# A change to a kernel

A Trainium2 kernel in raw Bass for eight cores. Each change is traced through the code before it is run; then its result is given, and at the end why.

## The inputs

From the reference program:

~~~python
kernel_name = 'mk_xattn_seq_d4_seqx_r4_b9c2e9'
~~~

The reference program's inputs, by name, type and shape, before any split over the cores:

~~~text
x: float32 [8, 256, 256]
ctx_768: float32 [8, 77, 192]
mask_BxS2_if1: int32 [8, 77]
L0_xattn_ln1_g: float32 [256]
L0_xattn_ln1_b: float32 [256]
L0_xattn_ln2_g: float32 [256]
L0_xattn_ln2_b: float32 [256]
L0_xattn_ln3_g: float32 [256]
L0_xattn_ln3_b: float32 [256]
L0_xattn_sa_wq: float32 [256, 1024]
L0_xattn_sa_wk: float32 [256, 1024]
L0_xattn_sa_wv: float32 [256, 1024]
L0_xattn_sa_wo: float32 [1024, 256]
L0_xattn_sa_bo: float32 [256]
L0_xattn_ca_wq: float32 [256, 1024]
L0_xattn_ca_wk: float32 [192, 1024]
L0_xattn_ca_wv: float32 [192, 1024]
L0_xattn_ca_wo: float32 [1024, 256]
L0_xattn_ca_bo: float32 [256]
L0_xattn_ff_w1: float32 [256, 2048]
L0_xattn_ff_b1: float32 [2048]
L0_xattn_ff_w2: float32 [1024, 256]
L0_xattn_ff_b2: float32 [256]
L1_xattn_wq1: float32 [1024, 256]
L1_xattn_wk1: float32 [1024, 256]
L1_xattn_wv1: float32 [1024, 256]
L1_xattn_wo1: float32 [256, 1024]
L1_xattn_bo1: float32 [256]
L1_xattn_wq2: float32 [1024, 256]
L1_xattn_wk2: float32 [1024, 192]
L1_xattn_wv2: float32 [1024, 192]
L1_xattn_wo2: float32 [256, 1024]
L1_xattn_bo2: float32 [256]
L1_xattn_w_geglu: float32 [2048, 256]
L1_xattn_b_geglu: float32 [2048]
L1_xattn_w_ffout: float32 [256, 1024]
L1_xattn_b_ffout: float32 [256]
L1_xattn_ln1_g: float32 [256]
L1_xattn_ln1_b: float32 [256]
L1_xattn_ln2_g: float32 [256]
L1_xattn_ln2_b: float32 [256]
L1_xattn_ln3_g: float32 [256]
L1_xattn_ln3_b: float32 [256]
L2_xattn_Wq: float32 [256, 2048]
L2_xattn_Wk: float32 [192, 2048]
L2_xattn_Wv: float32 [192, 2048]
L2_xattn_Wo: float32 [2048, 256]
L2_xattn_gamma: float32 [256]
L2_xattn_beta: float32 [256]
L3_xattn_ln1_g: float32 [256]
L3_xattn_ln1_b: float32 [256]
L3_xattn_ln2_g: float32 [256]
L3_xattn_ln2_b: float32 [256]
L3_xattn_ln3_g: float32 [256]
L3_xattn_ln3_b: float32 [256]
L3_xattn_Wq1: float32 [256, 1024]
L3_xattn_Wk1: float32 [256, 1024]
L3_xattn_Wv1: float32 [256, 1024]
L3_xattn_Wo1: float32 [1024, 256]
L3_xattn_bo1: float32 [256]
L3_xattn_Wq2: float32 [256, 1024]
L3_xattn_Wk2: float32 [192, 1024]
L3_xattn_Wv2: float32 [192, 1024]
L3_xattn_Wo2: float32 [1024, 256]
L3_xattn_bo2: float32 [256]
L3_xattn_Wff1: float32 [256, 2048]
L3_xattn_bff1: float32 [2048]
L3_xattn_Wff2: float32 [1024, 256]
L3_xattn_bff2: float32 [256]
~~~

## The kernel

This version passes the check below. Parts that the changes do not touch are left out, as marked.

~~~python
import numpy as np
import concourse.bass as bass
from concourse import mybir
F32 = mybir.dt.float32
F32R = mybir.dt.float32r
I32 = mybir.dt.int32
ALU = mybir.AluOpType
ACT = mybir.ActivationFunctionType
AX = mybir.AxisListType
P = 128
NCORES = 8
SEQ, DM = 256, 256
NKEY, DCTX = 77, 192
KEYP = NKEY + 1
HEADS, DH = 16, 64
DATT = HEADS * DH
SCALE = DH ** -0.5
PAIRS = HEADS // 2
DFF = 4 * DM
FFT = DFF // P
MHEADS, MDH = 8, 256
MPAIRS = MHEADS // 2
MSCALE = MDH ** -0.5
JT = SEQ // P
KT = DM // P
CROWS, CT = 96, DCTX // 96
CHUNK = 1024
NSLOT = 12
NSTAGE = 5
NWHOLE = 6
EPS = 1e-5
MASKED = 2.0 ** 127
BLOCKS = 3
PHASES = [("self", 0), ("cross", 0), ("ff", 0), ("self", 1), ("cross", 1), ("ff", 1), ("masked", 0),
          ("self", 2), ("cross", 2), ("ff", 2)]
MASKED_PHASE = 6
WARM_PRODUCTS = 5
IDLE_PRODUCTS = {8: 13, 9: 13}
EARLY_CONTEXT = MASKED_PHASE + 2
FOLD_AFTER = {1: 0, 2: 1, 4: 2, 5: 3}
FOLD_NAMES = ("MK", "MQ", "MV", "MO")
CHUNKS_OF = {
    "self": ["QK0", "V0", "QK1", "V1", "O0", "QK2", "QK3", "O1"],
    "cross": ["Q0", "O0", "Q1", "O1"],
    "ff": ["GA0", "GA1", "D0", "GA2", "GA3", "D1"],
    "masked": [],
}
CONTEXT = ["K0", "V0", "K1", "V1"]
SPLIT_NAMES = [(_g, _n) for _g, (_kind, _) in enumerate(PHASES) for _n in CHUNKS_OF[_kind]]
WHOLE_NAMES = []
# ... lines 51 to 55 left out
WHOLE_AFTER = {11: 1, 12: 1, 13: 1, 14: 1, 15: 1, 16: 1, 20: 1, 22: 2, 23: 1, 25: 1, 26: 3, 31: 4, 39: 3, 40: 1, 44: 3, 48: 3}
STREAM = []
# ... lines 58 to 61 left out
INDEX = {key: i for i, key in enumerate(STREAM)}
NCHUNKS = len(STREAM)
WHOLE = [INDEX[key] for key in WHOLE_NAMES]
SPLIT = [INDEX[key] for key in SPLIT_NAMES]
NTH = {i: n for part in (WHOLE, SPLIT) for n, i in enumerate(part)}
BY_VECTOR = SPLIT[0:3]
BY_POOL = SPLIT[3:]
BY_SCALAR = SPLIT[0:5]
SPLIT_BY = [13, 20, 25, 35, 40, 45, 48, 54, 54, 54]
def rows_of(i):
    g, name = STREAM[i]
    return CROWS if name[:2] in ("MK", "MV") or (PHASES[g][0] == "cross" and name[0] in "KV") else P
def build(nc, x_in, w_in, ctx_in, mask_in, ln_in, ffb_in, bias_in, mln_in, out):
    def sem(name):
        return nc.alloc_semaphore(name)
    def sb(name, shape, dtype=F32):
        return nc.alloc_sbuf_tensor(name, shape, dtype)
    def ps(name):
        return nc.alloc_psum_tensor(name, [P, 512], F32)
    X = sb("X", [P, JT, DM])
    W = sb("W", [P, NSLOT, 2, CHUNK], F32R)
# ... lines 83 to 98 left out
    qkh, qkl = sb("qkh", [P, 2, 512], F32R), sb("qkl", [P, 2, 512], F32R)
    qkT = sb("qkT", [P, 2, 512])
    V = sb("V", [P, JT, HEADS, DH])
# ... lines 102 to 106 left out
    sums, rsum = sb("sums", [P, 2, 4]), sb("rsum", [P, 2, 4])
    oTh, oTl = sb("oTh", [P, 2, SEQ], F32R), sb("oTl", [P, 2, SEQ], F32R)
    ctx = sb("ctx", [CROWS, CT, KEYP])
    maskint = sb("maskint", [1, NKEY], I32)
    mask32 = sb("mask32", [1, 2, KEYP])
    maskrow = sb("maskrow", [1, 2, KEYP], F32R)
    ones32, ones = sb("ones32", [1, P]), sb("ones", [1, P], F32R)
    warm = sb("warm", [P, 2])
    bankS = [ps("S0"), ps("S1")]
    bankT = [ps("T0"), ps("T1")]
    bankQ, bankO, bankM, bankA = ps("Q"), ps("O_ps"), ps("M"), ps("A")
    accum = bankA[:, :].rearrange("p (j d) -> p j d", j=JT)
    scorebank = [bankS[0], bankS[1], bankQ, bankO]
    headbank = [bankS[0], bankS[1], bankM]
    foldbank = {"cross": [bankS[0], bankT[0], bankS[0], bankS[1]], "ff": [bankO, bankQ, bankS[0], bankA],
                "last": [bankO, bankQ, bankT[0], bankA]}
    valuebank = [bankT[0], bankT[1], bankO, bankA]
    gatebank, upbank = [bankT[0], bankT[1], bankQ], [bankS[0], bankS[1], bankM]
    maskedbank = [bankM, bankT[1]]
    keybank = [bankQ, bankO]
    qkbank = [bankQ, bankM]
    x_loaded = [sem("x_loaded0"), sem("x_loaded1")]
    ln_loaded, ctx_loaded, ffb_loaded, mask_loaded, mln_loaded = [
        sem(n) for n in ("ln_loaded", "ctx_loaded", "ffb_loaded", "mask_loaded", "mln_loaded")]
    consts_made, mask_ready, warm_made = sem("consts_made"), sem("mask_ready"), sem("warm_made")
# ... lines 132 to 140 left out
    x_done, xb_done = sem("x_done"), sem("xb_done")
# ... lines 142 to 146 left out
    fold_ready, fold_done = sem("fold_ready"), sem("fold_done")
    S = {}
# ... lines 149 to 156 left out
        S[kind] = {n: sem(f"{kind}_{n}") for n in names.split()}
    went_on = {nc.gpsimd.engine: sem("pool_went_on"), nc.vector.engine: sem("dve_went_on")}
    def after(eng, semaphore, count):
        if count > 0:
            eng.wait_ge(semaphore, count)
    def hold(eng, semaphore, count):
        eng.wait_ge(semaphore, count)
        eng.sem_inc(went_on[eng.engine], 1)
    def norms(g):
        return sum(PHASES[i][0] != "masked" for i in range(g + 1))
# ... lines 167 to 179 left out
    def split_of(i):
        return (vector_split, 2 * BY_VECTOR.index(i) + 2) if i in BY_VECTOR else (pool_split, BY_POOL.index(i) + 1)
    def high(i):
        return W[0:rows_of(i), NTH[i] % NSLOT, 0, :]
    def low(i):
        return W[0:rows_of(i), NTH[i] % NSLOT, 1, :]
    def staged(i):
        return stage[0:rows_of(i), NTH[i] % NSTAGE, :]
    def stage_arrival(i):
        return stage_loaded[NTH[i] % NSTAGE], 16 * (NTH[i] // NSTAGE + 1)
    def whole(i):
        return W32[0:rows_of(i), NTH[i] % NWHOLE, :]
    def arrive(pe, g, name):
        i = INDEX[g, name]
        if i in WHOLE:
            pe.wait_ge(whole_loaded[NTH[i] % NWHOLE], 16 * (NTH[i] // NWHOLE + 1))
        else:
            pe.wait_ge(*split_of(i))
    def w_tile(g, name, lo, n):
        i = INDEX[g, name]
        return high(i)[:, lo:lo + n], low(i)[:, lo:lo + n]
    def whole_tile(g, name, lo, n):
        return whole(INDEX[g, name])[:, lo:lo + n]
    def product(o, lhs, rhs, start, stop, **kw):
        nc.tensor.matmul(o, lhs[0], rhs[0], start=start, stop=False, **kw)
        nc.tensor.matmul(o, lhs[0], rhs[1], start=False, stop=False, **kw)
        return nc.tensor.matmul(o, lhs[1], rhs[0], start=False, stop=stop, **kw)
    def product_early(pe, terms, late, high_there, low_there, starts=(0,), between=lambda: None):
        low_passes = []
        for n, (o, lhs, rhs, _) in enumerate(terms):
            if n < len(high_there):
                pe.wait_ge(*high_there[n])
            nc.tensor.matmul(o, lhs[0], rhs[0], start=(n in starts), stop=False, skip_group_check=True)
            nc.tensor.matmul(o, *((lhs[1], rhs[0]) if late else (lhs[0], rhs[1])), start=False, stop=False,
                             skip_group_check=True)
        between()
        for n, (o, lhs, rhs, last) in enumerate(terms):
            if n < len(low_there):
                pe.wait_ge(*low_there[n])
            low_passes.append(nc.tensor.matmul(o, *((lhs[0], rhs[1]) if late else (lhs[1], rhs[0])), start=False,
                                               stop=last, skip_group_check=True))
        return low_passes
    hT = [(hTh[:, k, :], hTl[:, k, :]) for k in range(KT)]
    def hT_there(g):
        return [[(hTh_by_act, norms(g)), (hTh_by_dve, norms(g))],
                [(hT_ready, KT * (norms(g) - 1) + k + 1) for k in range(KT)]]
    def hT_tokens(j):
        return [(hTh[:, k, j * P:(j + 1) * P], hTl[:, k, j * P:(j + 1) * P]) for k in range(KT)]
    def turnbank(g):
        return {"self": (bankM, bankS[1]), "cross": (bankT[0], bankT[1]), "ff": (bankM, bankQ),
                "masked": (bankM, bankT[1])}[PHASES[g][0]]
    def pe_turn_x(pe, g):
        masked = PHASES[g][0] == "masked"
        for _ in range(IDLE_PRODUCTS.get(g, 0)):
            nc.tensor.matmul(bankM[:, 0:P], ident[:, :], ident[:, :], start=True, stop=True)
        source = X if masked else xhat
        for k in range(KT):
            for j in range(JT):
                if k == 0:
                    if masked:
                        pe.wait_ge(x_done, JT * (g - 1) + j + 1)
                    else:
                        pe.wait_ge((xhat_ready, xhat_by_act)[j], norms(g))
                if k == 1 and g + 1 == EARLY_CONTEXT:
                    pe.wait_ge(S["cross"]["v_copied"], 2 * PHASES[EARLY_CONTEXT][1] + 1)
                t = nc.tensor.transpose(turnbank(g)[k][:, j * P:(j + 1) * P], source[:, j, k * P:(k + 1) * P],
                                        ident[:, :])
                if j == JT - 1:
                    t.then_inc(xT_ready, 1)
    def weigh_pair(pe, s, p, bank, heads, keys, values, there, at=0):
        for k, v in enumerate(values):
            for hh in range(2):
                if k == 0 and hh < len(there):
                    pe.wait_ge(*there[hh])
                m = nc.tensor.matmul(bank[hh * DH:(hh + 1) * DH, at:at + SEQ], v[:, 2 * p + hh, :],
                                     probT[0:keys, heads[hh][0], heads[hh][1] + k * SEQ:heads[hh][1] + (k + 1) * SEQ],
                                     start=(k == 0), stop=(k == len(values) - 1), skip_group_check=True)
        m.then_inc(s["o_ready"], 1)
    def o_project(pe, s, g, r, p):
        if p % 4 == 0:
            arrive(pe, g, f"O{p // 4}")
        if p == 0:
            after(pe, x_done, JT * g)
        rhs = w_tile(g, f"O{p // 4}", (p % 4) * DM, DM)
        terms = [(accum[:, j, :], [o[:, p % 2, j * P:(j + 1) * P] for o in (oTh, oTl)], rhs, p == PAIRS - 1)
                 for j in range(JT)]
        product_early(pe, terms, 0, [(s["o_high"], PAIRS * r + p + 1)], [(s["o_split"], PAIRS * r + p + 1)],
                      starts=(0,) if p == 0 else ())[-1].then_inc(s["o_step"], 1)
    def pe_self(pe, g):
        s, r = S["self"], PHASES[g][1]
        def qk(p):
            if p % 2 == 0 and INDEX[g, f"QK{p // 2}"] != BY_SCALAR[0]:
                arrive(pe, g, f"QK{p // 2}")
            if p > 0:
                pe.wait_ge(s["qk_split"], PAIRS * r + p)
            if p == 0:
                after(pe, fold_done, folded_before(g) - 1)
                if g + 1 == EARLY_CONTEXT:
                    pe.wait_ge(S["cross"]["k_copied"], 2 * r + 1)
            terms = [(bankQ[:, half * SEQ:(half + 1) * SEQ],
                      w_tile(g, f"QK{p // 2}", half * 512 + k * 256 + (p % 2) * P, P), hT[k], k == KT - 1)
                     for k in range(KT) for half in range(2)]
            if p == 0 and g == 0:
                for n, (q, h) in enumerate(((0, 0), (0, 1), (1, 0))):
                    for k in range(KT):
                        for half in range(2):
                            o, lhs, rhs, _ = terms[2 * k + half]
                            if n == 0 and k == 0:
                                pe.wait_ge(scalar_high, half + 1)
                            if n < 2 and half == 0:
                                pe.wait_ge(*hT_there(g)[n][k])
                            if n == 2 and k == 0:
                                pe.wait_ge(vector_split, half + 1)
                            m = nc.tensor.matmul(o, lhs[q], rhs[h], start=(n == 0 and k == 0 and half == 0),
                                                 stop=(n == 2 and k == KT - 1), skip_group_check=True)
                m.then_inc(s["qk_ready"], 1)
                return
            there = [[signal for signal in part for half in range(2)] for part in hT_there(g)] if p == 0 else ((), ())
            product_early(pe, terms, 1, *there)[-1].then_inc(s["qk_ready"], 1)
        def values(n):
            half, j = n // 2, n % 2
            if n == 0 and g == 0:
                pe.wait_ge(scalar_high, 2 * BY_SCALAR.index(INDEX[g, "V0"]) + 2)
                w = [w_tile(g, "V0", k * 512, 512) for k in range(KT)]
                for m, (h, q) in enumerate(((0, 0), (1, 0), (0, 1))):
                    for j in range(JT):
                        for k in range(KT):
                            if m == 2 and j == 0 and k == 0:
                                arrive(pe, g, "V0")
                            v = nc.tensor.matmul(valuebank[j][:, :], hT_tokens(j)[k][h], w[k][q], start=(m == 0 and k == 0),
                                                 stop=(m == 2 and k == KT - 1), skip_group_check=True)
                        if m == 2:
                            v.then_inc(s["v_ready"], 1)
                return
            if n == 1 and g == 0:
                return
            if j == 0:
                arrive(pe, g, f"V{half}")
            if n == 2 and g + 1 == EARLY_CONTEXT:
                pe.wait_ge(S["cross"]["k_copied"], 2 * r + 2)
            if n == 3:
                after(pe, fold_done, folded_before(g))
            for k in range(KT):
                m = product(valuebank[n][:, :], hT_tokens(j)[k], w_tile(g, f"V{half}", k * 512, 512),
                            start=(k == 0), stop=(k == KT - 1))
            m.then_inc(s["v_ready"], 1)
        def scores(p):
            pe.wait_ge(s["qk_high"], PAIRS * r + p + 1)
            if p == 0:
                after(pe, fold_done, folded_before(g))
                if g + 1 == EARLY_CONTEXT:
                    pe.wait_ge(S["cross"]["v_copied"], 2 * r + 2)
            else:
                pe.wait_ge(s["p_norm"], HEADS * r + 2 * p - 1)
            u = p % 2
            halves_ = [slice(0, DH), slice(DH, 2 * DH)]
            for n, (q, k) in enumerate(((qkh, qkh), (qkl, qkh), (qkh, qkl))):
                if n == 1:
                    pe.wait_ge(s["qk_split"], PAIRS * r + p + 1)
                for j in range(JT):
                    for hh, i in enumerate(halves_):
                        m = nc.tensor.matmul(headbank[(2 * p + hh) % 3][:, j * SEQ:(j + 1) * SEQ],
                                             q[i, u, j * P:(j + 1) * P], k[i, u, SEQ:2 * SEQ],
                                             start=(n == 0 and j == 0), stop=(n == 2), skip_group_check=True)
            m.then_inc(s["s_ready"], 1)
        def turn(h):
            pe.wait_ge(s["p_norm"], HEADS * r + h + 1)
            if h < 2:
                pe.wait_ge(s[("v_by_act", "v_by_dve")[h]], 2 * r + 1)
            else:
                pe.wait_ge(s[("pT_by_act", "pT_by_dve")[h % 2]], PAIRS * r + h // 2)
            for k in range(JT):
                for j in range(JT):
                    t = nc.tensor.transpose(bankT[h % 2][:, k * SEQ + j * P:k * SEQ + (j + 1) * P],
                                            prob[:, h % 2, j * SEQ + k * P:j * SEQ + (k + 1) * P],
                                            ident[:, :])
            t.then_inc(s["pT_ready"], 1)
        def weigh(p):
            after(pe, s["o_split"], PAIRS * r + p)
            if p == 0:
                pe.wait_ge(s["v_by_act"], 2 * r + 2)
                pe.wait_ge(s["v_by_dve"], 2 * r + 2)
            there = [(s[n], PAIRS * r + p + 1) for n in ("pT_by_act", "pT_by_dve")]
            weigh_pair(pe, s, p, bankO, [(0, 0), (1, 0)], P, [V[:, j, :, :] for j in range(JT)], there)
# ... lines 364 to 369 left out
        values(3)
        for p in range(PAIRS):
            if p + 1 < PAIRS:
                scores(p + 1)
            turn(2 * p)
            if p == PAIRS - 1:
                o_project(pe, s, g, r, PAIRS - 3)
            turn(2 * p + 1)
            if p + 2 < PAIRS:
                qk(p + 2)
            elif p + 2 == PAIRS and g + 1 != EARLY_CONTEXT:
                cross_keys(pe, g + 1, 0)
            if p >= 1 and p != PAIRS - 2:
                o_project(pe, s, g, r, p - 1)
            weigh(p)
        if g + 1 != EARLY_CONTEXT:
            cross_values(pe, g + 1, 0, (0,))
        o_project(pe, s, g, r, PAIRS - 1)
        if g + 1 != EARLY_CONTEXT:
            cross_values(pe, g + 1, 0, (1, 2, 3))
            cross_keys(pe, g + 1, 1)
        if g + 1 in FOLD_AFTER:
            fold_unit(pe, g + 1, 0, (0,))
        pe_turn_x(pe, g + 1)
        if g + 1 in FOLD_AFTER:
            fold_unit(pe, g + 1, 0, (1,))
    def cross_keys(pe, g, half):
        s, r = S["cross"], PHASES[g][1]
        arrive(pe, g, f"K{half}")
        if r == 0 and half == 0:
            pe.wait_ge(ctx_loaded, 16)
            pe.wait_ge(ctx_padded, 1)
        for i in range(4):
            for c in range(CT):
                m = nc.tensor.matmul(keybank[half][:, i * KEYP:(i + 1) * KEYP],
                                     whole_tile(g, f"K{half}", c * 512 + i * P, P), ctx[:, c, :],
                                     start=(c == 0), stop=(c == CT - 1))
        m.then_inc(s["k_ready"], 1)
    def cross_valuebank(g, half):
        return bankS[1] if half == 0 else bankS[0] if g == EARLY_CONTEXT else bankA
    def cross_values(pe, g, half, quarters=range(4)):
        s, r = S["cross"], PHASES[g][1]
        if 0 in quarters:
            arrive(pe, g, f"V{half}")
        for q in quarters:
            n, c = q // CT * SEQ, q % CT
            m = nc.tensor.matmul(cross_valuebank(g, half)[0:NKEY, n:n + SEQ], ctx[:, c, 0:NKEY],
                                 whole_tile(g, f"V{half}", c * 512 + n, SEQ), start=(c == 0), stop=(c == CT - 1))
        if 3 in quarters:
            m.then_inc(s["v_ready"], 1)
    def pe_cross(pe, g):
        s, r = S["cross"], PHASES[g][1]
        def query(p):
            if p % 4 == 0:
                arrive(pe, g, f"Q{p // 4}")
            after(pe, s["q_copied"], PAIRS * r + p - 1)
            terms = [(query_bank(p), w_tile(g, f"Q{p // 4}", k * 512 + (p % 4) * P, P), hT[k], k == KT - 1)
                     for k in range(KT)]
            low = product_early(pe, terms, 1, *(hT_there(g) if p == 0 else ((), ())))
            low[-1].then_inc(s["q_ready"], 1)
        def scores(p):
            if p in (0, PAIRS // 2):
                pe.wait_ge(s["k_copied"], 2 * r + 1 + p // (PAIRS // 2))
            if p >= 2:
                pe.wait_ge(s["p_norm"], PAIRS * r + p - 1)
            if p == 0 and g in FOLD_AFTER:
                pe.wait_ge(fold_done, folded_before(g) + 1)
            if p == 1:
                pe.wait_ge(s["v_copied"], 2 * r + 1)
            u = p % 2
            pe.wait_ge(s["q_copied"], PAIRS * r + p + 1)
            for j in range(JT):
                m = nc.tensor.matmul(bankS[u][:, j * 2 * KEYP:(j + 1) * 2 * KEYP], qkT[:, u, j * P:(j + 1) * P],
                                     kT[:, p, :, :].rearrange("p e c -> p (e c)"), start=True, stop=True)
            m.then_inc(s["s_ready"], 1)
        def turn(p):
            pe.wait_ge(s["p_norm"], PAIRS * r + p + 1)
            if p >= 2:
                pe.wait_ge(s["pT_copied"], PAIRS * r + p - 1)
            turn_quad(p % 2, bankT[p % 2]).then_inc(s["pT_ready"], 1)
        def weigh(p):
            after(pe, s["o_split"], PAIRS * r + p - p % 2)
            if p == 0:
                pe.wait_ge(s["v_copied"], 2 * r + 2)
                pe.wait_ge(s["k_copied"], 2 * r + 2)
            weigh_pair(pe, s, p, bankM if p == PAIRS - 1 else bankO, [(p % 2, 0), (p % 2, SEQ)], NKEY, [Vc[:, :, :]],
                       [(s["pT_copied"], PAIRS * r + p + 1)], 0 if p == PAIRS - 1 else p % 2 * SEQ)
        query(0)
        query(1)
        scores(0)
        query(2)
        scores(1)
        if g != EARLY_CONTEXT:
            pe.wait_ge(x_done, JT * g)
            cross_values(pe, g, 1)
        query(3)
        for a in range(0, PAIRS, 2):
            for p in (a, a + 1):
                if p + 2 < PAIRS:
                    scores(p + 2)
                turn(p)
# ... lines 471 to 484 left out
        pe_fold(pe, g)
    def query_bank(p):
        return qkbank[p % 2][:, 0:SEQ]
    def turn_quad(u, bank):
        for j in range(JT):
            for hh in range(2):
                i, o = 2 * j + hh, quad_of(j, hh)
                t = nc.tensor.transpose(bank[0:NKEY, o * P:(o + 1) * P], prob[:, u, i * NKEY:(i + 1) * NKEY], ident[:, :])
        return t
    def folded_before(g):
        return MPAIRS * sum(i < g for i in FOLD_AFTER)
    def fold_bank(g, u):
        return foldbank["last" if g + 1 == MASKED_PHASE else PHASES[g][0]][u]
    def fold_unit(pe, g, u, parts=(0, 1)):
# ... lines 499 to 502 left out
        bank = fold_bank(g, u)
        if bank is bankA:
            pe.wait_ge(x_done, JT * (g + 1))
        if stage_ > 0 and stage_ != 2:
            pe.wait_ge(fold_done, MPAIRS * (stage_ - 1) + u + 1)
        if stage_ in (0, 2):
            for i in range(4):
# ... lines 510 to 529 left out
    def pe_fold(pe, g):
        ahead = MPAIRS - 2 if g + 1 == MASKED_PHASE else MPAIRS - 1
        if g in FOLD_AFTER:
            for u in range(1, ahead):
                fold_unit(pe, g, u)
        if g + 1 < len(PHASES):
            pe_turn_x(pe, g + 1)
        if g in FOLD_AFTER:
            for u in range(ahead, MPAIRS):
                fold_unit(pe, g, u)
    def pe_ff(pe, g):
        s, r = S["ff"], PHASES[g][1]
        def up(i):
            if i % 2 == 0:
                arrive(pe, g, f"GA{i // 2}")
            after(pe, s["f_split"], FFT * r + i - 2)
            if i < 2:
                after(pe, fold_done, folded_before(g) - 1 + i)
            terms = [(bank[i % 3][:, 0:SEQ], w_tile(g, f"GA{i // 2}", half * 512 + k * 256 + (i % 2) * P, P), hT[k],
                      k == KT - 1) for half, bank in enumerate((gatebank, upbank)) for k in range(KT)]
            if i == 0:
                there = [[signal for signal in part for half in range(2)] for part in hT_there(g)]
                low = product_early(pe, [terms[half * KT + k] for k in range(KT) for half in range(2)], 1, *there,
                                    starts=(0, 1))
                low[-2].then_inc(s["g_ready"], 1)
            else:
                low = product_early(pe, terms[:KT], 1, (), ()) + product_early(pe, terms[KT:], 1, (), ())
                low[KT - 1].then_inc(s["g_ready"], 1)
            low[-1].then_inc(s["a_ready"], 1)
        def down(i):
            if i % 4 == 0:
                arrive(pe, g, f"D{i // 4}")
            if i == 0:
                after(pe, x_done, JT * g)
            rhs = w_tile(g, f"D{i // 4}", (i % 4) * DM, DM)
            terms = [(accum[:, j, :], [f[:, i % 2, j * P:(j + 1) * P] for f in (qkh, qkl)], rhs, i == FFT - 1)
                     for j in range(JT)]
            product_early(pe, terms, 0, [(s["f_high"], FFT * r + i + 1)], [(s["f_split"], FFT * r + i + 1)],
                          starts=(0,) if i == 0 else ())[-1].then_inc(s["f_step"], 1)
        up(0)
        up(1)
        for i in range(2, FFT):
            up(i)
            down(i - 2)
        if g in FOLD_AFTER:
            fold_unit(pe, g, 0)
        down(FFT - 2)
        down(FFT - 1)
        pe_fold(pe, g)
    def pe_masked(pe, g):
        s = S["masked"]
        def scores(u):
            if u == 0:
                pe.wait_ge(fold_done, MPAIRS * 2)
            for j in range(JT):
                o = scorebank[u][:, j * 2 * KEYP:(j + 1) * 2 * KEYP]
                for k in range(KT):
                    if u == 0 and j == 0:
                        pe.wait_ge((xT_by_act, xT_by_dve)[k], 1)
                    m = nc.tensor.matmul(o, xT[:, k, j * P:(j + 1) * P],
                                         mkT[:, 4 * u + 2 * k:4 * u + 2 * k + 2, :].rearrange("p i c -> p (i c)"),
                                         start=False, stop=(k == KT - 1), skip_group_check=True)
            m.then_inc(s["s_ready"], 1)
        def turn(u):
            pe.wait_ge(s["p_norm"], u + 1)
            if u == 1:
                pe.wait_ge(xT_by_dve, 1)
            after(pe, s["pT_copied"], u - 1)
            turn_quad(u % 2, maskedbank[u % 2]).then_inc(s["pT_ready"], 1)
        def weigh(u):
            if u == 0:
                pe.wait_ge(fold_done, MPAIRS * 4)
            pe.wait_ge(s["pT_copied"], u + 1)
            for j in range(JT):
                for hh in range(2):
                    i = quad_of(j, hh)
                    m = nc.tensor.matmul(accum[:, j, :], probT[0:NKEY, u % 2, i * P:(i + 1) * P],
                                         mv_[0:NKEY, (2 * u + hh) * MDH:(2 * u + hh + 1) * MDH],
                                         start=(u == 0 and j == 0 and hh == 0), stop=(u == MPAIRS - 1 and hh == 1),
                                         skip_group_check=True)
            m.then_inc(s["o_step"], 1)
        def mask(u):
            if u == 0:
                pe.wait_ge(mask_ready, 3)
            if u == 2:
                pe.wait_ge(fold_done, MPAIRS * 3 + 2)
            for j in range(JT):
                nc.tensor.matmul(scorebank[u][:, j * 2 * KEYP:(j + 1) * 2 * KEYP], ones[:, :],
                                 maskrow[:, :, :].rearrange("p e c -> p (e c)"), start=(j == 0), stop=False,
                                 skip_group_check=True)
        for u in range(MPAIRS):
            mask(u)
        scores(0)
        scores(1)
        scores(2)
        for u in range(MPAIRS):
            turn(u)
            if u + 3 < MPAIRS:
                scores(u + 3)
            if u >= 1:
                weigh(u - 1)
        weigh(MPAIRS - 1)
        cross_keys(pe, EARLY_CONTEXT, 0)
        cross_values(pe, EARLY_CONTEXT, 0)
        cross_keys(pe, EARLY_CONTEXT, 1)
        cross_values(pe, EARLY_CONTEXT, 1, (0, 1))
        pe_turn_x(pe, g + 1)
        cross_values(pe, EARLY_CONTEXT, 1, (2, 3))
    def copy(o, i):
        return nc.scalar.activation(o, i, ACT.Copy)
    def act_split(act, i, halves_=range(2)):
        for half in halves_:
            if half == 0:
                act.wait_ge(*stage_arrival(i))
            part = slice(half * CHUNK // 2, (half + 1) * CHUNK // 2)
            copy(high(i)[:, part], staged(i)[:, part]).then_inc(scalar_high, 1)
    def act_xhat(act, g):
        act.wait_ge(xhat_centred, norms(g))
        act.wait_ge(rstd_ready, g + 1)
        nc.scalar.activation(xhat[:, 1, :], xhat[:, 1, :], ACT.Copy, scale=rstd[:, 1:2]).then_inc(xhat_by_act, 1)
    def act_hT_high(act, g):
        n = norms(g)
        act.wait_ge(xT_ready, KT * g + 1)
        gain, offset = gain_of(g, 0)
        nc.scalar.activation(hTh[:, 0, :], turnbank(g)[0][:, 0:SEQ], ACT.Identity, scale=gain, bias=offset)\
            .then_inc(hTh_by_act, 1)
        act.wait_ge(hTh_by_dve, n)
        gain, offset = gain_of(g, 1)
        nc.scalar.activation(turnbank(g)[1][:, 0:SEQ], turnbank(g)[1][:, 0:SEQ], ACT.Identity, scale=gain, bias=offset)\
            .then_inc(hT32_by_act, 1)
    def act_x_copy(act, g):
        act.wait_ge(xT_ready, KT * g + 1)
        copy(xT[:, 0, :], turnbank(g)[0][:, 0:SEQ]).then_inc(xT_by_act, 1)
    def act_o_high(act, s, r, p, bank=bankO):
        act.wait_ge(s["o_ready"], PAIRS * r + p + 1)
        after(act, s["o_step"], PAIRS * r + p - 1)
        copy(oTh[:, p % 2, :], bank[:, 0:SEQ]).then_inc(s["o_high"], 1)
    def act_bias(act, g):
        n = norms(g) + 1
        if PHASES[g][0] != "masked" and n < norms(len(PHASES) - 1):
            after(act, xb_done, n - 1)
            act.dma_start(bias[:, n % 2, :], bias_in[n:n + 1, :].partition_broadcast(P)).then_inc(bias_loaded[n % 2], 16)
    def act_k_copy(act, r, half):
        s = S["cross"]
        if half == 0:
            act.wait_ge(keys_zeroed, 1)
        act.wait_ge(s["k_ready"], 2 * r + half + 1)
        for e in range(2):
            i = copy(*key_columns(half, e))
        i.then_inc(s["k_copied"], 1)
    def act_cross_v(act, g, half):
        s, r = S["cross"], PHASES[g][1]
        act.wait_ge(s["v_ready"], 2 * r + half + 1)
        copy(Vc[:, 8 * half:8 * half + 8, :], bank_pairs(cross_valuebank(g, half), NKEY)).then_inc(s["v_copied"], 1)
    def act_self(act, g):
        s, r = S["self"], PHASES[g][1]
        c = S["cross"]
        def qk_high(p):
            act.wait_ge(s["qk_ready"], PAIRS * r + p + 1)
            after(act, s["s_ready"], PAIRS * r + p - 1)
            nc.scalar.activation(qkh[:, p % 2, 0:SEQ], bankQ[:, 0:SEQ], ACT.Copy, scale=SCALE)
            copy(qkh[:, p % 2, SEQ:512], bankQ[:, SEQ:512]).then_inc(s["qk_high"], 1)
        def v_copy(n):
            half, j = n // 2, n % 2
            act.wait_ge(s["v_ready"], 4 * r + n + 1)
            copy(value_columns(P, j, half), bank_pairs(valuebank[n], P)).then_inc(s["v_by_act"], 1)
        def exps(h):
            act.wait_ge(s["max_ready"], HEADS * r + h + 1)
            u, hh = h // 2 % 2, h % 2
            bank = headbank[h % 3]
            for j in range(JT):
                e = nc.scalar.activation(bank[:, j * SEQ:(j + 1) * SEQ],
                                         bank[:, j * SEQ:(j + 1) * SEQ], ACT.Exp,
                                         bias=negmax[:, hh, j:j + 1], accum_out=sums[:, u, 2 * hh + j:2 * hh + j + 1])
            e.then_inc(s["exp_done"], 1)
        def pT_copy(h):
            act.wait_ge(s["pT_ready"], HEADS * r + h + 1)
            after(act, s["o_ready"], PAIRS * r + h // 2)
            copy(probT[:, h % 2, :], bankT[h % 2][:, :]).then_inc(s["pT_by_act"], 1)
        qk_high(0)
        if g == 0:
# ... lines 711 to 740 left out
    def value_columns(keys, j, half):
        return V[0:keys, j, 8 * half:8 * half + 8, :]
    def bank_pairs(bank, keys):
        return bank[0:keys, :].rearrange("p (i d) -> p i d", i=8)
    def key_columns(half, e):
        rows_ = slice(e * DH, (e + 1) * DH)
        return (kT[rows_, half * 4:(half + 1) * 4, e, :],
                keybank[half][rows_, 0:4 * KEYP].rearrange("p (i c) -> p i c", i=4))
    def act_cross(act, g):
        s, r = S["cross"], PHASES[g][1]
        def q_copy(p):
            act.wait_ge(s["q_ready"], PAIRS * r + p + 1)
            after(act, s["s_ready"], PAIRS * r + p - 1)
            nc.scalar.activation(qkT[:, p % 2, 0:SEQ], query_bank(p), ACT.Copy, scale=SCALE)\
                .then_inc(s["q_copied"], 1)
        def exps(p):
            act.wait_ge(s["max_ready"], PAIRS * r + p + 1)
            for j in range(JT):
                e = exp_tiles(p % 2, bankS[p % 2], j)
            e.then_inc(s["exp_done"], 1)
        def group_high(a):
            act.wait_ge(s["o_ready"], PAIRS * r + a + 2)
            after(act, s["o_step"], PAIRS * r + a)
            copy(oTh[:, :, :].rearrange("p u t -> p (u t)"), bankO[:, :]).then_inc(s["o_high"], 2)
        q_copy(0)
        q_copy(1)
# ... lines 767 to 781 left out
        def last_high():
            act_o_high(act, s, r, PAIRS - 2)
            act_o_high(act, s, r, PAIRS - 1, bankM)
        act_fold(act, g, last_high, ACT.Gelu)
        act_bias(act, g)
    def exp_tiles(u, bank, j):
        for hh in range(2):
            i = 2 * j + hh
            scores = bank[:, i * KEYP:i * KEYP + NKEY]
            e = nc.scalar.activation(scores, scores, ACT.Exp, bias=negmax[:, u, i:i + 1], accum_out=sums[:, u, i:i + 1])
        return e
    def quad_of(j, hh):
        return 2 * hh + j
    def act_fold_copy(act, g, u):
        stage_ = FOLD_AFTER[g]
        act.wait_ge(fold_ready, MPAIRS * stage_ + u + 1)
        source = fold_bank(g, u)
        if stage_ == 3:
            i = copy(mv_[:, 512 * u:512 * (u + 1)], source[0:KEYP, :])
        else:
            i = nc.scalar.activation((mkT if stage_ == 1 else foldT)[:, 4 * u:4 * u + 4, :],
                                     source[:, 0:4 * KEYP].rearrange("p (i c) -> p i c", i=4), ACT.Copy,
                                     scale=MSCALE if stage_ == 1 else 1.0)
        i.then_inc(fold_done, 1)
    def act_fold(act, g, before_last=lambda: None, table=None):
        def load_table():
            if table is not None:
                nc.scalar.activation(warm[:, 1:2], warm[:, 0:1], table)
        def fold_copy(u):
            act_fold_copy(act, g, u)
# ... lines 812 to 826 left out
    def act_ff(act, g):
# ... lines 828 to 830 left out
        def gelu(i):
            act.wait_ge(s["g_ready"], FFT * r + i + 1)
            after(act, s["f_ready"], FFT * r + i - 1)
            nc.scalar.activation(prob[:, i % 2, 0:SEQ], gatebank[i % 3][:, 0:SEQ], ACT.Gelu,
                                 bias=ffb[:, r, FFT + i:FFT + i + 1]).then_inc(s["gelu_done"], 1)
        def f_high(i):
            act.wait_ge(s["f_ready"], FFT * r + i + 1)
            after(act, s["f_step"], FFT * r + i - 1)
            copy(qkh[:, i % 2, 0:SEQ], upbank[i % 3][:, 0:SEQ]).then_inc(s["f_high"], 1)
        for i in range(FFT):
            gelu(i)
# ... lines 842 to 846 left out
        def exps(u):
            act.wait_ge(s["max_ready"], u + 1)
            for j in range(JT):
                e = exp_tiles(u % 2, scorebank[u], j)
            e.then_inc(s["exp_done"], 1)
# ... lines 852 to 859 left out
    def minus(o, a, high_):
        return nc.vector.tensor_tensor(o, a, high_.bitcast(F32), ALU.subtract)
    def dve_split(dve, i, halves_=range(2)):
        for half in halves_:
            dve.wait_ge(scalar_high, 2 * BY_SCALAR.index(i) + half + 1)
            part = slice(half * CHUNK // 2, (half + 1) * CHUNK // 2)
            minus(low(i)[:, part], staged(i)[:, part], high(i)[:, part]).then_inc(vector_split, 1)
    def dve_stats(dve, n, written):
        for j in range(JT):
            hold(dve, *written(j))
            nc.vector.bn_stats(bnst[:, j, 0:6], X[:, j, :]).then_inc(bn_ready, 1)
        for j in range(JT):
            hold(dve, bn_ready, JT * n + j + 1)
            nc.vector.bn_aggr(mv[:, j, :], bnst[:, j, :]).then_inc(ln_stats, 1)
        dve.wait_ge(ln_stats, JT * (n + 1))
    def dve_xhat(dve, g):
        nc.vector.tensor_scalar(xhat[:, 1, :], X[:, 1, :], mv[:, 1, 0:1], None, ALU.subtract).then_inc(xhat_centred, 1)
        dve.wait_ge(rstd_ready, g + 1)
        nc.vector.tensor_scalar(xhat[:, 0, :], X[:, 0, :], mv[:, 0, 0:1], rstd[:, 0:1],
                                ALU.subtract, ALU.mult).then_inc(xhat_ready, 1)
    def gain_of(g, k):
        kind, blk = PHASES[g]
        row = blk * 3 + ("self", "cross", "ff").index(kind)
        return lnT[:, 0, row, k:k + 1], lnT[:, 1, row, k:k + 1]
    def gain_of(g, k):
        kind, blk = PHASES[g]
        row = blk * 3 + ("self", "cross", "ff").index(kind)
        return lnT[:, 0, row, k:k + 1], lnT[:, 1, row, k:k + 1]
    def dve_hT_low(dve, g):
        n = norms(g)
        first, second = [bank[:, 0:SEQ] for bank in turnbank(g)]
        dve.wait_ge(xT_ready, KT * (g + 1))
        nc.vector.tensor_scalar(hTh[:, 1, :], second, *gain_of(g, 1), ALU.mult, ALU.add).then_inc(hTh_by_dve, 1)
        dve.wait_ge(hTh_by_act, n)
        nc.vector.tensor_scalar(first, first, *gain_of(g, 0), ALU.mult, ALU.add).then_inc(hT32_by_dve, 1)
        hold(dve, hT32_by_dve, n)
        minus(hTl[:, 0, :], first, hTh[:, 0, :]).then_inc(hT_ready, 1)
        dve.wait_ge(hT32_by_act, n)
        minus(hTl[:, 1, :], second, hTh[:, 1, :]).then_inc(hT_ready, 1)
    def dve_norm_into(dve, g):
        if PHASES[g][0] == "masked":
            dve.wait_ge(xT_ready, KT * (g + 1))
            nc.vector.tensor_copy(xT[:, 1, :], turnbank(g)[1][:, 0:SEQ]).then_inc(xT_by_dve, 1)
        else:
            dve_stats(dve, g, lambda j: (x_done, JT * (g - 1) + j + 1))
            dve_xhat(dve, g)
            dve_hT_low(dve, g)
    def dve_mask(dve):
        dve.wait_ge(mask_loaded, 16)
        dve.wait_ge(consts_made, 2)
        for e in range(2):
            i = nc.vector.tensor_scalar(mask32[:, e, 0:NKEY], maskint[:, :], 0.0, 1.0, ALU.not_equal, ALU.subtract)
        i.then_inc(mask_ready, 1)
        dve.wait_ge(mask_ready, 1)
        nc.vector.tensor_scalar(maskrow[:, :, :], mask32[:, :, :], MASKED, None, ALU.mult).then_inc(mask_ready, 1)
        nc.vector.tensor_copy(ones[:, :], ones32[:, :]).then_inc(mask_ready, 1)
    def dve_o_low(dve, s, r, p, bank=bankO):
        dve.wait_ge(s["o_high"], PAIRS * r + p + 1)
        minus(oTl[:, p % 2, :], bank[:, 0:SEQ], oTh[:, p % 2, :]).then_inc(s["o_split"], 1)
    def dve_residual(dve, g, step, count):
        dve.wait_ge(step, count)
        dve.wait_ge(xb_done, norms(g))
        for j in range(JT):
            nc.vector.tensor_tensor(X[:, j, :], accum[:, j, :], X[:, j, :], ALU.add).then_inc(x_done, 1)
    def dve_self(dve, g):
        s, r = S["self"], PHASES[g][1]
        c = S["cross"]
        def maxima(h):
            dve.wait_ge(s["s_ready"], PAIRS * r + h // 2 + 1)
            nc.vector.tensor_reduce(negmax[:, h % 2, 0:JT], headbank[h % 3][:, :].rearrange("p (j k) -> p j k", j=JT),
                                    AX.X, ALU.max, negate=True).then_inc(s["max_ready"], 1)
        def v_copy(n):
            half, j = n // 2, n % 2
            dve.wait_ge(s["v_ready"], 4 * r + n + 1)
            nc.vector.tensor_copy(value_columns(P, j, half), bank_pairs(valuebank[n], P)).then_inc(s["v_by_dve"], 1)
        def normalise(h):
            u, at = h // 2 % 2, slice(2 * (h % 2), 2 * (h % 2) + 2)
            dve.wait_ge(s["exp_done"], HEADS * r + h + 1)
            nc.vector.reciprocal(rsum[:, u, at], sums[:, u, at]).then_inc(s["sum_inv"], 1)
            dve.wait_ge(s["sum_inv"], HEADS * r + h + 1)
            after(dve, s["pT_ready"], HEADS * r + h - 1)
            nc.vector.tensor_tensor(prob[:, h % 2, :].rearrange("p (j k) -> p j k", j=JT),
                                    headbank[h % 3][:, :].rearrange("p (j k) -> p j k", j=JT),
                                    rsum[:, u, at].unsqueeze(2).broadcast_to([P, JT, SEQ]), ALU.mult)\
                .then_inc(s["p_norm"], 1)
        def pT_copy(h):
            dve.wait_ge(s["pT_ready"], HEADS * r + h + 1)
            after(dve, s["o_ready"], PAIRS * r + h // 2)
            nc.vector.tensor_copy(probT[:, h % 2, :], bankT[h % 2][:, :]).then_inc(s["pT_by_dve"], 1)
        def qk_low(p):
            dve.wait_ge(s["qk_high"], PAIRS * r + p + 1)
            nc.vector.scalar_tensor_tensor(qkl[:, p % 2, 0:SEQ], bankQ[:, 0:SEQ], SCALE, qkh[:, p % 2, 0:SEQ].bitcast(F32),
                                           ALU.mult, ALU.subtract)
            minus(qkl[:, p % 2, SEQ:512], bankQ[:, SEQ:512], qkh[:, p % 2, SEQ:512]).then_inc(s["qk_split"], 1)
        qk_low(0)
        if g == 0:
            dve_split(dve, BY_VECTOR[2])
        v_copy(1)
        maxima(0)
        maxima(1)
        qk_low(1)
        normalise(0)
        v_copy(3)
        for p in range(PAIRS):
            normalise(2 * p + 1)
            if p > 0:
                dve_o_low(dve, s, r, p - 1)
            if p + 1 < PAIRS:
                maxima(2 * p + 2)
                maxima(2 * p + 3)
            pT_copy(2 * p + 1)
            if p + 1 < PAIRS:
                normalise(2 * p + 2)
            if p + 2 < PAIRS:
                qk_low(p + 2)
        dve_o_low(dve, s, r, PAIRS - 1)
        dve_residual(dve, g, s["o_step"], PAIRS * (r + 1))
        dve_stats(dve, g + 1, lambda j: (x_done, JT * g + j + 1))
        dve_xhat(dve, g + 1)
        dve_hT_low(dve, g + 1)
    def quad(u):
        return prob[:, u, 0:4 * NKEY].rearrange("p (i k) -> p i k", i=4)
    def bank_quad(bank):
        return bank[:, 0:4 * KEYP].rearrange("p (i k) -> p i k", i=4)[:, :, 0:NKEY]
    def dve_cross(dve, g):
        s, r = S["cross"], PHASES[g][1]
        def maxima(p):
            dve.wait_ge(s["s_ready"], PAIRS * r + p + 1)
            nc.vector.tensor_reduce(negmax[:, p % 2, :], bank_quad(bankS[p % 2]), AX.X, ALU.max, negate=True)\
                .then_inc(s["max_ready"], 1)
        def pT_copy(p):
            after(dve, s["o_ready"], PAIRS * r + p - 1)
            pT_copy_quad(dve, s, PAIRS * r, p, bankT[p % 2])
        def normalise(p):
            after(dve, s["pT_ready"], PAIRS * r + p - 1)
            normalise_quad(dve, s, PAIRS * r, p, bankS[p % 2])
        def group_low(a):
            dve.wait_ge(s["o_high"], PAIRS * r + a + 2)
            minus(oTl[:, :, :].rearrange("p u t -> p (u t)"), bankO[:, :], oTh[:, :, :].rearrange("p u t -> p (u t)"))                .then_inc(s["o_split"], 2)
        maxima(0)
        maxima(1)
# ... lines 1001 to 1018 left out
    def normalise_quad(dve, s, done, p, bank):
        dve.wait_ge(s["exp_done"], done + p + 1)
        nc.vector.reciprocal(rsum[:, p % 2, :], sums[:, p % 2, :]).then_inc(s["sum_inv"], 1)
        dve.wait_ge(s["sum_inv"], done + p + 1)
        nc.vector.tensor_tensor(quad(p % 2), bank_quad(bank), rsum[:, p % 2, :].unsqueeze(2).broadcast_to([P, 4, NKEY]),
                                ALU.mult).then_inc(s["p_norm"], 1)
    def pT_copy_quad(dve, s, done, p, bank):
        dve.wait_ge(s["pT_ready"], done + p + 1)
        nc.vector.tensor_copy(probT[0:NKEY, p % 2, :], bank[0:NKEY, :]).then_inc(s["pT_copied"], 1)
    def dve_ff(dve, g):
        s, r = S["ff"], PHASES[g][1]
        def gate(i):
            dve.wait_ge(s["a_ready"], FFT * r + i + 1)
            dve.wait_ge(s["gelu_done"], FFT * r + i + 1)
            a = upbank[i % 3][:, 0:SEQ]
            nc.vector.scalar_tensor_tensor(a, a, ffb[:, r, i:i + 1], prob[:, i % 2, 0:SEQ], ALU.add, ALU.mult)\
                .then_inc(s["f_ready"], 1)
        def f_low(i):
            dve.wait_ge(s["f_high"], FFT * r + i + 1)
            minus(qkl[:, i % 2, 0:SEQ], upbank[i % 3][:, 0:SEQ], qkh[:, i % 2, 0:SEQ]).then_inc(s["f_split"], 1)
        for i in range(FFT):
            gate(i)
# ... lines 1041 to 1044 left out
    def dve_masked(dve, g):
        s = S["masked"]
        def maxima(u):
            dve.wait_ge(s["s_ready"], u + 1)
            if u >= 2:
                dve.wait_ge(s["exp_done"], u - 1)
            nc.vector.tensor_reduce(negmax[:, u % 2, :], bank_quad(scorebank[u]), AX.X, ALU.max, negate=True)\
                .then_inc(s["max_ready"], 1)
        def normalise(u):
            after(dve, s["pT_ready"], u - 1)
            normalise_quad(dve, s, 0, u, scorebank[u])
        def pT_copy(u):
            after(dve, s["o_step"], u - 1)
            pT_copy_quad(dve, s, 0, u, maskedbank[u % 2])
# ... lines 1059 to 1063 left out
        for u in range(MPAIRS):
# ... lines 1065 to 1067 left out
            if u + 2 < MPAIRS:
                normalise(u + 2)
        dve.wait_ge(s["o_step"], MPAIRS)
        for j in range(JT):
            nc.vector.tensor_tensor(X[:, j, :], accum[:, j, :], X[:, j, :], ALU.add).then_inc(s["r_ready"], 1)
        dve_stats(dve, g, lambda j: (s["r_ready"], j + 1))
        dve.wait_ge(mln_loaded, 32)
# ... lines 1075 to 1079 left out
        for j in range(JT):
            dve.wait_ge(s["y_ready"], j + 1)
            nc.vector.scalar_tensor_tensor(X[:, j, :], X[:, j, :], rstd[:, j:j + 1], mln[:, 1, :], ALU.mult, ALU.add)\
                .then_inc(x_done, 1)
        dve_stats(dve, g + 1, lambda j: (x_done, JT * g + j + 1))
        dve_xhat(dve, g + 1)
        dve_hT_low(dve, g + 1)
    def pool_rsqrt(pool, g):
        hold(pool, ln_stats, JT * (g + 1))
        nc.gpsimd.tensor_tensor(rstd[:, :], mv[:, :, 1], halves[:, :], ALU.pow).then_inc(rstd_ready, 1)
    def pool_bias(pool, g):
        n = norms(g) - 1
        hold(pool, xhat_ready, n + 1)
        hold(pool, bias_loaded[n % 2], 16 * (n // 2 + 1))
        nc.gpsimd.tensor_tensor(X[:, :, :], X[:, :, :], bias[:, n % 2:n % 2 + 1, :].broadcast_to([P, JT, DM]), ALU.add)\
            .then_inc(xb_done, 1)
    def pool_stream(pool, g, chunks, between):
        if PHASES[g][0] != "masked":
            hold(pool, xhat_ready, norms(g))
        for n, i in enumerate(chunks):
# ... lines 1100 to 1103 left out
            else:
# ... lines 1105 to 1108 left out
                hold(pool, pool_high, NTH[i] - len(BY_SCALAR) + 1)
            nc.gpsimd.tensor_tensor(low(i), staged(i), high(i).bitcast(F32), ALU.subtract).then_inc(pool_split, 1)
        if len(chunks) <= 2:
            between()
    def pool_between(pool, g):
        kind = PHASES[g][0]
        if kind != "masked":
            pool_bias(pool, g)
    PE = {"self": pe_self, "cross": pe_cross, "ff": pe_ff, "masked": pe_masked}
    ACTE = {"self": act_self, "cross": act_cross, "ff": act_ff, "masked": act_masked}
    DVE = {"self": dve_self, "cross": dve_cross, "ff": dve_ff, "masked": dve_masked}
# ... lines 1120 to 1196 left out
        def _(pe):
            pe.wait_ge(warm_made, 2)
            for _ in range(WARM_PRODUCTS):
                nc.tensor.matmul(bankM[:, 0:SEQ], prob[:, 0, 0:P], prob[:, 0, 0:SEQ], start=True, stop=True)
            pe.wait_ge(consts_made, 3)
            pe_turn_x(pe, 0)
            for _ in range(WARM_PRODUCTS):
                nc.tensor.matmul(bankS[0][:, 0:P], ident[:, :], ident[:, :], start=True, stop=True)
            for g, (kind, _) in enumerate(PHASES):
                PE[kind](pe, g)
def side_by_side(parts):
    c = np.concatenate(parts, axis=1)
    return np.concatenate([c, c[:P - len(c)]]) if len(c) < P else c
def chunks_of_phase(kind, w):
    def cols(m, rows, lo, n):
        return [m[k:k + rows, lo:lo + n] for k in range(0, len(m), rows)]
    def tall(m, n):
        return side_by_side([m[P * (4 * n + i):P * (4 * n + i + 1)] for i in range(4)])
# ... lines 1215 to 1239 left out
def kernel(**inputs):
# ... lines 1241 to 1272 left out
    args = [nc.dram_tensor(n, per_core[0][n].shape, mybir.dt.from_np(per_core[0][n].dtype), kind="ExternalInput").ap()
            for n in order]
    out = nc.dram_tensor("out", (SEQ, DM), F32, kind="ExternalOutput").ap()
# ... lines 1276 to 1279 left out
~~~

## The check

Each version is built for the chip and then run in the instruction-level simulator with its race detector on. The run must end, and the outputs must be finite and agree with the reference within bounds. A version can fail by a data race, a semaphore race, a deadlock, NaN or inf, wrong values, a read of memory that it has not written, or a refusal by the build. The simulator fills memory that was never written with NaN and refuses most reads of bytes that still belong to an earlier tile.

## Change 1, to the kernel above

~~~diff
--- before.py
+++ after.py
@@ -35,7 +35,7 @@
           ("self", 2), ("cross", 2), ("ff", 2)]
 MASKED_PHASE = 6
 WARM_PRODUCTS = 5
-IDLE_PRODUCTS = {8: 13, 9: 13}
+IDLE_PRODUCTS = {8: 17, 9: 17}
 EARLY_CONTEXT = MASKED_PHASE + 2
 FOLD_AFTER = {1: 0, 2: 1, 4: 2, 5: 3}
 FOLD_NAMES = ("MK", "MQ", "MV", "MO")
@@ -116,6 +116,8 @@
     bankT = [ps("T0"), ps("T1")]
     bankQ, bankO, bankM, bankA = ps("Q"), ps("O_ps"), ps("M"), ps("A")
     accum = bankA[:, :].rearrange("p (j d) -> p j d", j=JT)
+    def down_sum(g, j):
+        return bankO[:, 0:DM] if g == len(PHASES) - 1 and j == 1 else accum[:, j, :]
     scorebank = [bankS[0], bankS[1], bankQ, bankO]
     headbank = [bankS[0], bankS[1], bankM]
     foldbank = {"cross": [bankS[0], bankT[0], bankS[0], bankS[1]], "ff": [bankO, bankQ, bankS[0], bankA],
@@ -240,8 +242,6 @@
                         pe.wait_ge(x_done, JT * (g - 1) + j + 1)
                     else:
                         pe.wait_ge((xhat_ready, xhat_by_act)[j], norms(g))
-                if k == 1 and g + 1 == EARLY_CONTEXT:
-                    pe.wait_ge(S["cross"]["v_copied"], 2 * PHASES[EARLY_CONTEXT][1] + 1)
                 t = nc.tensor.transpose(turnbank(g)[k][:, j * P:(j + 1) * P], source[:, j, k * P:(k + 1) * P],
                                         ident[:, :])
                 if j == JT - 1:
@@ -298,6 +298,8 @@
             product_early(pe, terms, 1, *there)[-1].then_inc(s["qk_ready"], 1)
         def values(n):
             half, j = n // 2, n % 2
+            if n == 0 and g + 1 == EARLY_CONTEXT:
+                pe.wait_ge(S["cross"]["v_copied"], 2 * r + 1)
             if n == 0 and g == 0:
                 pe.wait_ge(scalar_high, 2 * BY_SCALAR.index(INDEX[g, "V0"]) + 2)
                 w = [w_tile(g, "V0", k * 512, 512) for k in range(KT)]
@@ -379,8 +381,10 @@
                 qk(p + 2)
             elif p + 2 == PAIRS and g + 1 != EARLY_CONTEXT:
                 cross_keys(pe, g + 1, 0)
-            if p >= 1 and p != PAIRS - 2:
+            if p >= 1 and p < PAIRS - 3 or p == PAIRS - 1:
                 o_project(pe, s, g, r, p - 1)
+            elif p == (PAIRS - 2 if g + 1 == EARLY_CONTEXT else PAIRS - 3):
+                o_project(pe, s, g, r, PAIRS - 4)
             weigh(p)
         if g + 1 != EARLY_CONTEXT:
             cross_values(pe, g + 1, 0, (0,))
@@ -406,7 +410,9 @@
                                      start=(c == 0), stop=(c == CT - 1))
         m.then_inc(s["k_ready"], 1)
     def cross_valuebank(g, half):
-        return bankS[1] if half == 0 else bankS[0] if g == EARLY_CONTEXT else bankA
+        if g == EARLY_CONTEXT:
+            return (bankT[0], bankS[0])[half]
+        return (bankS[1], bankA)[half]
     def cross_values(pe, g, half, quarters=range(4)):
         s, r = S["cross"], PHASES[g][1]
         if 0 in quarters:
@@ -425,8 +431,15 @@
             after(pe, s["q_copied"], PAIRS * r + p - 1)
             terms = [(query_bank(p), w_tile(g, f"Q{p // 4}", k * 512 + (p % 4) * P, P), hT[k], k == KT - 1)
                      for k in range(KT)]
-            low = product_early(pe, terms, 1, *(hT_there(g) if p == 0 else ((), ())))
-            low[-1].then_inc(s["q_ready"], 1)
+            product_early(pe, terms, 1, (), ())[-1].then_inc(s["q_ready"], 1)
+        def first_queries():
+            arrive(pe, g, "Q0")
+            after(pe, s["q_copied"], PAIRS * r)
+            terms = [(query_bank(p), w_tile(g, "Q0", k * 512 + p * P, P), hT[k], k == KT - 1)
+                     for p in range(2) for k in range(KT)]
+            low = product_early(pe, terms, 1, *hT_there(g), starts=(0, KT))
+            for p in range(2):
+                low[KT * p + KT - 1].then_inc(s["q_ready"], 1)
         def scores(p):
             if p in (0, PAIRS // 2):
                 pe.wait_ge(s["k_copied"], 2 * r + 1 + p // (PAIRS // 2))
@@ -454,8 +467,7 @@
                 pe.wait_ge(s["k_copied"], 2 * r + 2)
             weigh_pair(pe, s, p, bankM if p == PAIRS - 1 else bankO, [(p % 2, 0), (p % 2, SEQ)], NKEY, [Vc[:, :, :]],
                        [(s["pT_copied"], PAIRS * r + p + 1)], 0 if p == PAIRS - 1 else p % 2 * SEQ)
-        query(0)
-        query(1)
+        first_queries()
         scores(0)
         query(2)
         scores(1)
@@ -562,10 +574,15 @@
             if i == 0:
                 after(pe, x_done, JT * g)
             rhs = w_tile(g, f"D{i // 4}", (i % 4) * DM, DM)
-            terms = [(accum[:, j, :], [f[:, i % 2, j * P:(j + 1) * P] for f in (qkh, qkl)], rhs, i == FFT - 1)
+            terms = [(down_sum(g, j), [f[:, i % 2, j * P:(j + 1) * P] for f in (qkh, qkl)], rhs, i == FFT - 1)
                      for j in range(JT)]
-            product_early(pe, terms, 0, [(s["f_high"], FFT * r + i + 1)], [(s["f_split"], FFT * r + i + 1)],
-                          starts=(0,) if i == 0 else ())[-1].then_inc(s["f_step"], 1)
+            there = (s["f_high"], FFT * r + i + 1), (s["f_split"], FFT * r + i + 1)
+            if (g, i) == (len(PHASES) - 1, FFT - 1):
+                for j in range(JT):
+                    product_early(pe, terms[j:j + 1], 0, there[0:1], there[1:2], starts=())[-1].then_inc(s["f_step"], 1)
+                return
+            product_early(pe, terms, 0, there[0:1], there[1:2],
+                          starts=() if i > 0 else (0, 1) if g == len(PHASES) - 1 else (0,))[-1].then_inc(s["f_step"], 1)
         up(0)
         up(1)
         for i in range(2, FFT):
@@ -622,6 +639,7 @@
         scores(0)
         scores(1)
         scores(2)
+        cross_values(pe, EARLY_CONTEXT, 0, (0,))
         for u in range(MPAIRS):
             turn(u)
             if u + 3 < MPAIRS:
@@ -630,7 +648,7 @@
                 weigh(u - 1)
         weigh(MPAIRS - 1)
         cross_keys(pe, EARLY_CONTEXT, 0)
-        cross_values(pe, EARLY_CONTEXT, 0)
+        cross_values(pe, EARLY_CONTEXT, 0, (1, 2, 3))
         cross_keys(pe, EARLY_CONTEXT, 1)
         cross_values(pe, EARLY_CONTEXT, 1, (0, 1))
         pe_turn_x(pe, g + 1)
@@ -920,7 +938,9 @@
         dve.wait_ge(step, count)
         dve.wait_ge(xb_done, norms(g))
         for j in range(JT):
-            nc.vector.tensor_tensor(X[:, j, :], accum[:, j, :], X[:, j, :], ALU.add).then_inc(x_done, 1)
+            if j == 1 and g == len(PHASES) - 1:
+                dve.wait_ge(step, count + 1)
+            nc.vector.tensor_tensor(X[:, j, :], down_sum(g, j), X[:, j, :], ALU.add).then_inc(x_done, 1)
     def dve_self(dve, g):
         s, r = S["self"], PHASES[g][1]
         c = S["cross"]
~~~

### Trace

1. The hunks in order.
- `IDLE_PRODUCTS` goes from 13 to 17 at phases 8 and 9 (bankM).
- `down_sum` puts token half 1 of the last ff (g=9) in bankO.
- `pe_turn_x` loses the `v_copied` wait; `values(0)` of g=7 gains it.
- `o_project(4)` moves to trip p=6 in g=7.
- `cross_valuebank(8, 0)` becomes bankT[0] instead of bankS[1].
- `first_queries` merges queries 0 and 1 (bankQ, bankM).
- `down` of g=9 raises `f_step` twice at i=7; `dve_residual` waits `count + 1`.
- `pe_masked` issues quarter 0 of the early values after `scores(2)` and quarters 1 to 3 after `weigh(3)`.

2. Idle products. They write bankM before the transposes, as the 13 did, with the same neighbours on PE. The extra four start where the first thirteen already ran, so the wait set before bankM is the same. Closed.

3. Is bankO free for `down(0)` of g=9? Its last tenant is phase 8: `group_high`, `group_low` and `act_o_high(PAIRS - 2)` read it. `dve_o_low`/`group_low` raise `o_split` after reading, and `o_project` waits `s["o_split"], PAIRS * r + p + 1` at p=7. PE has passed that before phase 9. The ff banks are T0, T1, Q and S0, S1, M, and g=9 is not in `FOLD_AFTER`. Free.

4. Start flags there: `starts=(0, 1)` at i=0 gives each bank its own clearing matmul. The Trainium skill's PSUM page says such a start clears the bits of its whole bank; the two halves now lie in different banks, so both need one, and both have one. From i=1 on, starts is `()`. The last trip passes `terms[j:j+1]` with starts `()`, so both accumulate.

5. `f_step` at r=2: i=0..6 raise 17 to 23, then 24 after j=0 and 25 after j=1. With the residual's count taken as FFT*(r+1)=24 (the call is left out), DVE reads bankA at 24 and waits 25 for bankO. While PE finishes bankO, DVE is in another bank. The `f_high` wait peaks at 16+7-1=22. Closed by `dve.wait_ge(step, count + 1)`.

6. `first_queries`: terms are (p0,k0), (p0,k1), (p1,k0), (p1,k1). The two high waits fall on terms 0 and 1, which covers both hTh tiles for terms 2 and 3. The low waits fall likewise. starts (0, 2) are the first terms of bankQ and bankM. The results at indexes 1 and 3 are the last of each query. The merged wait `q_copied, PAIRS * r` equals the old wait of query 1. Closed.

7. `o_project` order. For g≠7: p=1..4 give 0..3, p=5 gives 4, p=7 gives 5 then 6, then 7 after the loop: the old sequence. For g=7, project 4 comes at p=6 before `weigh(6)`. Could that starve ACT? `act_o_high(5)` needs `o_step` 8r+4, met by project 3 at p=4. `act_o_high(6)` needs 8r+5, met by project 4, which is ahead of `weigh(6)` on PE. No cycle, and oTh slot 0 is rewritten only after project 4.

8. The removed wait guarded bankS[1], `turnbank(7)[1]`, against the early values. With half 0 in bankT[0], bankS[1] last held masked scores u=1, and `turn(1)` waited `p_norm` ≥ 2, after DVE's read. `values(0)` writes bankT[0] only after `v_copied` 5. That end closes.

9. Now the start of bankT[0]'s new tenancy. Does the open group survive between quarter 0 and quarter 1? Masked turns go to bankM and bankT[1], scores(3) to bankO, weigh to bankA; nothing on PE touches bankT[0] in between. The has_written bits stay as quarter 0 left them.

10. Chunk V0 of phase 8: does `arrive` early stall for ever? Fold chunks are consumed by `pe_fold(5)` before `pe_masked`, and K0 and V0 are neighbours within six slots. The release lines are left out; the printed lines show no cycle.

11. Who held bankT[0] before quarter 0? `foldbank["last"]` is `[bankO, bankQ, bankT[0], bankA]`, and `fold_bank(5, 2)` takes it because g+1 == MASKED_PHASE. So unit 2 of stage 3 sits in bankT[0], written by PE in `pe_fold(5)` with `ahead = MPAIRS - 2` = 2: unit 1, then `pe_turn_x(6)`, then units 2 and 3. The reader is ACT: `copy(mv_[:, 512 * u:512 * (u + 1)], source[0:KEYP, :])`, raising `fold_done` to 12+2+1=15.

12. What has PE waited for when it issues quarter 0? `mask(2)` waits `fold_done` 12+2=14, which covers units 0 and 1 (bankO, bankQ). `scores(0)` waits 8, then `xT_by_act` 1 and `xT_by_dve` 1. `scores(1)` and `scores(2)` wait for nothing. `cross_values` waits only `arrive`. The wait for 16 is in `weigh(0)`, after `turn(1)`, so it comes too late. No printed wait asks for 15.

13. Could `xT_by_act` imply it? ACT is FIFO, and this would hold only if `act_x_copy(6)` came after the copy of unit 2. That order is in the left-out part of `act_fold`. PE turns x before unit 2, so the x copy's data is ready before unit 2 exists, and the split at `ahead` suggests that ACT copies x first. With that order ACT may still be reading bankT[0] when PE's quarter 0 writes it. The old code did not meet this: it wrote early values only after `weigh(3)`, behind `fold_done` 16.

14. Effect: a write by PE to `bankT[0][0:77, 0:256]` against ACT's read of rows 0 to 77 of the same bank. The Trainium skill's PSUM page says two engines in one bank and quadrant at once is a collision the hardware does not arbitrate. The values in `mv_` for unit 2 could also be overwritten first, but the unordered pair is met before any output is compared.

15. Weighing: steps 2 to 10 close or show nothing. Step 12 leaves bankT[0] handed from fold unit 2 to the early values with no wait for its copy; only an unseen ACT order could close it. The forecast is a data race on bankT[0] at the start of the masked phase.

Verdict before the run: it fails with a data race (chance of passing: 18 in 100).

### Result

The version failed with a data race.

~~~text
PsumBankConflict: PSUM bank conflict (core 0): PE WRITE(T0) and the earlier Activation READ(T0) both use PSUM bank 2, partitions 0-31, and nothing orders them: the earlier instruction is Activation instruction #322 and engine PE is only synchronized with Activation instructions through #321.
Prior Instruction I-1253 : ACT Activation wait:S[fold_ready]>=15 out=[dt.float32@V_set+1024:[[2048, 78], [1, 512]]] in=[dt.float32@T0_set:[[512, 78], [1, 512]], 0, 1, 0] func=ActivationFunctionType.Copy  update:S[fold_done]++1
Current Instruction I-4944 :  PE Matmult wait:S[whole_loaded1]>=80 out=[dt.float32@T0_set:[[512, 77], [1, 256]]] in=[dt.float32@W32_set+1024:[[6144, 96], [1, 256]], dt.float32@ctx_set:[[156, 96], [1, 77]]] start_tensor_calc=True stop_tensor_calc=False tile_size=(128, 128) tile_position=(0, 0) 
~~~

## Trying a fix

Step 12 found it, and step 11 the tenant: Activation instruction #322, waiting for fold_ready>=15, still reads T0 for unit 2 when PE's quarter 0 writes 77 rows there. Quarter 0 needs fold_done at MPAIRS * 3 + 3 = 15; PE has waited only for 14.

~~~diff
--- before.py
+++ after.py
@@ -640,4 +640,5 @@
         scores(1)
         scores(2)
+        pe.wait_ge(fold_done, MPAIRS * 3 + 3)
         cross_values(pe, EARLY_CONTEXT, 0, (0,))
         for u in range(MPAIRS):
~~~

fold_done reaches 15 only when the unit 2 copy completes, so the wait orders quarter 0 after that read. A deadlock is unlikely: fold_unit(5, 2) and the first three masked scores precede the wait on PE, so ACT's copy needs nothing issued behind it. The main risk is a second fault hidden later, in the moved bankO sum, first_queries or the shifted v_copied wait; recounting those found no open handover. Chance of passing: 88 in 100.

The patched version passed the check.

The run confirms that waiting for 15 cures the fault and does not deadlock. It asks for exactly the count that quarter 0 needs. As PE issues in order, it also holds `turn(0)` and all that follows quarter 0 until that copy is done. "still reads T0" says too much: the message reports no order, not an overlap in time. The deadlock argument rests on ACT's left-out order. The other hunks passed together, none tested alone, and the patched version was not run on a chip.

## Why change 1 failed

The rule, in the message and on the Trainium skill's PSUM page, is that accesses by two engines to one bank and quadrant must be ordered. Before the change, the early values came after `weigh(MPAIRS - 1)`, behind the wait for 16, and half 0 used bankS[1].

On a chip an overlap gives a collision error with wrong reads, and quarter 0 could replace unit 2 before it is copied. Whether they overlap there is not run.

The trace in hindsight. The forecast was right, and steps 11 and 12 decided it. Step 13 rested on the left-out order in `act_fold`; the message settles its doubt, since nothing that PE has waited for covers the copy. Step 5 took the count 24 from a left-out call, and step 10 leaned on unprinted release lines. The patched version passed with those parts unchanged, so the simulator found no fault in them. Recounted, `f_step` 17 to 25 and `fold_done` 14, 15 and 16 stand. Step 14 names the wrong place: quarter 0 does not write `mv_`; it could replace unit 2's values in bankT[0] before they reach `mv_`. Step 12's "No printed wait asks for 15" holds only up to quarter 0: `after(pe, fold_done, folded_before(g) - 1)` in `qk` asks for 16 - 1 = 15 in phase 7, which is too late to help.

To carry over. When a PSUM tenant is moved to another bank and issued earlier, find the last accesses to the bank by the other engines and check that the writing engine is ordered after each. Where a semaphore gives that order directly, compare the count the access's increment reaches with the largest count the writing engine has already waited for; a chain through other waits serves as well.
